# A change to a kernel

A Trainium2 kernel in raw Bass for eight cores. Each change is traced through the code before it is run; then its result is given, and at the end why.

## The inputs

From the reference program:

~~~python
kernel_name = 'mk_sandwich_d1_jaxref_1024_3c224f'
def setup_inputs(seed: int = 0):
    np.random.seed(seed)
    _w = jnp.asarray
    def _L0_attn_setup():
        import jax, jax.numpy as jnp
        import numpy as np
        D_MODEL = 1024
        NUM_HEADS = 16
        D_K = D_MODEL // NUM_HEADS
        key = jax.random.key(seed)
        ks = jax.random.split(key, 9)
        s = 1.0 / np.sqrt(D_MODEL)
        x = jax.random.normal(ks[0], (2, 2048, D_MODEL), dtype=jnp.float32)
        Wq = jax.random.uniform(ks[1], (D_MODEL, D_MODEL), jnp.float32, -s, s)
        bq = jax.random.uniform(ks[2], (D_MODEL,), jnp.float32, -s, s)
        Wk = jax.random.uniform(ks[3], (D_MODEL, D_MODEL), jnp.float32, -s, s)
        bk = jax.random.uniform(ks[4], (D_MODEL,), jnp.float32, -s, s)
        Wv = jax.random.uniform(ks[5], (D_MODEL, D_MODEL), jnp.float32, -s, s)
        bv = jax.random.uniform(ks[6], (D_MODEL,), jnp.float32, -s, s)
        Wo = jax.random.uniform(ks[7], (D_MODEL, D_MODEL), jnp.float32, -s, s)
        bo = jax.random.uniform(ks[8], (D_MODEL,), jnp.float32, -s, s)
        return {'x': x, 'Wq': Wq, 'bq': bq, 'Wk': Wk, 'bk': bk, 'Wv': Wv, 'bv': bv, 'Wo': Wo, 'bo': bo}
    _L0_attn_in = _L0_attn_setup()
    def _L0_ffn_setup():
        import jax, jax.numpy as jnp
        import numpy as np
        DIM = 1024
        HIDDEN = 3072
        SCALE = 1.0 / 127.0
        def _dequant(w_int, dtype):
            return w_int.astype(dtype) * jnp.asarray(SCALE, dtype)
        key = jax.random.key(seed)
        k_x, k_g, k_u, k_d = jax.random.split(key, 4)
        x = jax.random.normal(k_x, (4, 2048, DIM), dtype=jnp.float32)
        w_gate = jax.random.randint(k_g, (HIDDEN, DIM), -127, 128, dtype=jnp.int32)
        w_up = jax.random.randint(k_u, (HIDDEN, DIM), -127, 128, dtype=jnp.int32)
        w_down = jax.random.randint(k_d, (DIM, HIDDEN), -127, 128, dtype=jnp.int32)
        return {'x': x, 'w_gate': w_gate, 'w_up': w_up, 'w_down': w_down}
    _L0_ffn_in = _L0_ffn_setup()
    _d = {
        "L0_attn_x": _L0_attn_in["x"],
        "L0_attn_Wq": _L0_attn_in["Wq"],
        "L0_attn_bq": _L0_attn_in["bq"],
        "L0_attn_Wk": _L0_attn_in["Wk"],
        "L0_attn_bk": _L0_attn_in["bk"],
        "L0_attn_Wv": _L0_attn_in["Wv"],
        "L0_attn_bv": _L0_attn_in["bv"],
        "L0_attn_Wo": _L0_attn_in["Wo"],
        "L0_attn_bo": _L0_attn_in["bo"],
        "L0_ffn_w_gate": _L0_ffn_in["w_gate"],
        "L0_ffn_w_up": _L0_ffn_in["w_up"],
        "L0_ffn_w_down": _L0_ffn_in["w_down"],
    }
    _x0 = _d["L0_attn_x"]
    _d["L0_attn_x"] = jax.random.normal(jax.random.fold_in(jax.random.key(seed), 1), (32, 2048, 1024), dtype=_x0.dtype)
    del _x0
    return _d
~~~

## The kernel

This version passes the check below. Parts that the changes do not touch are left out, as marked.

~~~python
import contextlib
import numpy as np
import concourse.bass as bass
import concourse.mybir as mybir
from concourse.bass_utils import run_bass_kernel_spmd
F32 = mybir.dt.float32
BF16 = mybir.dt.bfloat16
I32 = mybir.dt.int32
AF = mybir.ActivationFunctionType
ALU = mybir.AluOpType
D = 1024
S = 2048
NSEQ = 4
FF = 3072
EPS = 1e-5
QSC = 1.0 / 127.0
NPAIR = 8
NHC = FF // 128
RING = 5
NST = 6
VW = 132
OW = 66
KVW = 2048 + 512 + 16 * VW
NGAP = 128
class Plan:
    def __init__(self, nseq):
        self.nblk = 4 * nseq
        self.items = []
        self.bank = {}
        self.bank_was = {}
        self.bank_now = {}
        self.lnb = {}
        self.lnb_was = {}
        self.lnb_now = {}
        self.of = {}
        self.of_was = {}
        self.of_now = {}
        self.st = {}
        self.st_was = {}
        self.st_now = {}
        self.ring_key = []
        self.ring_no = {}
        self.ring_was = {}
        self.stores_at = {}
        self.res_at = {}
        self.nk = 0
        self.nv = 0
        self.kno = {}
        self.vno = {}
    def add(self, *item):
        self.items.append(item)
        return item
    def take_bank(self, item, b):
        self.bank[item] = b
        self.bank_was[item] = self.bank_now.get(b)
        self.bank_now[b] = item
    def take_st(self, item):
        k = len(self.st) % NST
        self.st[item] = k
        self.st_was[item] = self.st_now.get(k)
        self.st_now[k] = item
def resident(kind, blk):
    return kind in "kvq" and blk <= 4
def make_plan(nseq):
    p = Plan(nseq)
    nblk = p.nblk
    npairs = nblk * NPAIR
    fill = {"banks": [6, 7, 4, 5, 0, 1, 2, 3], "i": 0}
    open_bank = [None]
    def next_bank():
        b = fill["banks"][fill["i"] % len(fill["banks"])]
        fill["i"] += 1
        return next_bank() if b == open_bank[0] else b
    tasks = []
    def pump(n):
        for _ in range(n):
            if not tasks:
                return
            task = tasks.pop(0)
            if next(task["gen"], None) is None:
                task["done"] = True
            else:
                tasks.insert(min(1, len(tasks)), task)
    def start_task(gen):
        task = {"gen": gen, "done": False}
        tasks.append(task)
        return task
    def advance(task):
        made = next(task["gen"], None)
        if made is None:
            task["done"] = True
            tasks.remove(task)
        return made != 0
    def ensure(task):
        while not task["done"]:
            assert advance(task), "a task waits for a tile that is still held"
    units_left = {}
    ring = {"loaded": 0, "released": 0, "free": [None] * RING}
    def load_units():
        while (ring["loaded"] < len(p.ring_key)
               and ring["loaded"] - ring["released"] < RING):
            n = ring["loaded"]
            p.ring_was[n] = ring["free"][n % RING]
            p.add("ring", n)
            ring["loaded"] += 1
    last_res = [None]
    def unit_done(key, item):
        if resident(key[0], key[1]):
            last_res[0] = item
            return
        units_left[key] -= 1
        if units_left[key] == 0:
            ring["free"][p.ring_no[key] % RING] = item
            ring["released"] += 1
            load_units()
    lnb_held = [False] * 3
    lnb_sets = {1: [0, 1, 2], 3: [1, 2]}
    def lnb_free(which):
        free = [sl for sl in lnb_sets[which] if not lnb_held[sl]]
        return free[0] if free else None
    def lnb_take(item, sl):
        lnb_held[sl] = True
        p.lnb[item] = sl
        p.lnb_was[item] = p.lnb_now.get(sl)
    def lnb_give(sl, item):
        lnb_held[sl] = False
        p.lnb_now[sl] = item
    def xin_load(n):
        if n < 4 * nblk:
            p.add("xin", n)
    ln1_tasks = {}
    def ln1_task(blk, t4):
        n = 4 * blk + t4
        if t4 >= 2:
            ensure(ln1_tasks[blk][t4 - 2])
        p.take_st(p.add("ln1a", n))
        yield 1
        while lnb_free(1) is None or (t4 > 0 and not ln1_tasks[blk][t4 - 1]["done"]):
            yield 0
        lnb_take(("ln1b", n), lnb_free(1))
        p.add("ln1b", n)
        xin_load(n + 2)
    def ln1_start(blk):
        for t4 in range(4):
            ln1_tasks[blk][t4] = start_task(ln1_task(blk, t4))
    def tr1(blk, t4):
        def go():
            ensure(ln1_tasks[blk][t4])
            item = ("tr1", 4 * blk + t4)
            p.take_bank(item, next_bank())
            p.add(*item)
            lnb_give(p.lnb[("ln1b", 4 * blk + t4)], item)
        return go, ()
    def kq(kind, blk, oc):
        key = (kind, blk, oc // 2)
        def go():
            item = (kind, blk, oc)
            p.take_bank(item, next_bank())
            unit_done(key, item)
            p.kno[item] = p.nk
            p.nk += 1
            p.add(*item)
        return go, (key,)
    def v(blk, n, t4):
        keys = (("v", blk, 2 * n), ("v", blk, 2 * n + 1))
        def go():
            item = ("v", blk, n, t4)
            p.take_bank(item, next_bank())
            for key in keys:
                unit_done(key, item)
            p.vno[item] = p.nv
            p.nv += 1
            p.add(*item)
        return go, keys
    of_task = [None] * 3
    of_busy = [False] * 3
    of_n = [0]
    def of_take(who):
        sl = of_n[0] % 3
        of_n[0] += 1
        while of_busy[sl]:
            assert advance(of_task[sl]), "a norm cannot go on"
        of_busy[sl] = True
        p.of[who] = sl
        p.of_was[who] = p.of_now.get(sl)
    def of_give(who):
        of_busy[p.of[who]] = False
        p.of_now[p.of[who]] = who
    lno_tasks = {}
    def xr_load(n):
        if n < 4 * nblk:
            p.add("xr", n)
# ... lines 193 to 209 left out
    def o(blk, t4, n):
        keys = (("o", blk, 2 * n), ("o", blk, 2 * n + 1))
        def go():
            item = ("o", blk, t4, n)
            p.take_bank(item, next_bank())
            for key in keys:
                unit_done(key, item)
            who = ("o", 4 * blk + t4)
            if n == 0:
                of_take(who)
            p.add(*item)
            if n == 1:
                lno_tasks[4 * blk + t4] = start_task(lno_task(blk, t4))
                of_task[p.of[who]] = lno_tasks[4 * blk + t4]
        return go, keys
    def tr3(blk, t4):
        def go():
            n = 4 * blk + t4
            ensure(lno_tasks[n])
            p.take_bank(("tr3", n), next_bank())
            p.add("tr3", n)
            lnb_give(p.lnb[("lno4", n)], ("tr3", n))
        return go, ()
    def gu(blk, hc, which):
        key = ("g", blk, hc)
        def go():
            item = ("gu"[which], blk, hc)
            p.take_bank(item, next_bank())
            unit_done(key, item)
            p.add(*item)
        return go, (key,)
    fin_tasks = {}
    def fin_task(blk, t4):
        n = 4 * blk + t4
        p.take_st(p.add("fin1", n))
        yield 1
        p.add("fin2", n)
        of_give(("f", n))
        yield 1
        p.add("fin3", n)
    def d(blk, t4):
        state = {}
        n4 = 4 * blk + t4
        def piece(n, third):
            def go():
                if third == 0:
                    state["b"] = next_bank()
                    p.take_bank(("d", n4, n), state["b"])
                    if n == 0:
                        if t4 >= 2:
                            ensure(fin_tasks[n4 - 2])
                        of_take(("f", n4))
                        p.add("xf", n4)
                open_bank[0] = state["b"] if third < 2 else None
                p.add("d", n4, n, third)
                if third == 2 and n == 1:
                    fin_tasks[n4] = start_task(fin_task(blk, t4))
                    of_task[p.of[("f", n4)]] = fin_tasks[n4]
            return go, ()
        return [piece(n, third) for n in range(2) for third in range(3)]
    def kv_load(P):
        if P < npairs:
            p.stores_at[P] = (p.nk, p.nv)
            p.add("kv", P)
    def tr_a(P):
        p.take_bank(("trA", P), next_bank())
        p.add("trA", P)
    def qk_step(i):
        p.add("qk", i)
    def pv_step(i):
        P = i // 8
        p.add("pv", i)
        if i % 8 == 7:
            kv_load(P + 2)
            p.add("epi", P)
    def t1_list(blk):
        ln1_tasks[blk] = [None] * 4
        return [tr1(blk, t4) for t4 in range(4)]
    def spread(into, extra, lo, hi):
        out = list(into)
        for k in reversed(range(len(extra))):
            out.insert(lo + (k + 1) * (hi - lo) // len(extra), extra[k])
        return out
    def k_list(blk):
        return [kq("k", blk, oc) for oc in range(8)]
    def q_list(blk):
        return [kq("q", blk, oc) for oc in range(8)]
    def v_list(blk):
        return [v(blk, n, t4) for n in range(2) for t4 in range(4)]
    def kv_list(blk):
        return [c for pair in zip(k_list(blk), v_list(blk)) for c in pair]
    pro = t1_list(0) + kv_list(0)
    for blk in range(1, 4):
        pro = spread(pro, t1_list(blk), len(pro) - 8, len(pro))
        if blk == 1:
            pro += q_list(0)
        pro += kv_list(blk)
    pro_end = q_list(1)
    phases = []
    for b in range(nblk):
        late = b >= nblk - 4
        place = {}
        def lay(chunks, g0, g1):
            for k, c in enumerate(chunks):
                place.setdefault(g0 + k * (g1 - g0) // len(chunks), []).append(c)
        gus = [gu(b - 1, hc, which) for hc in range(NHC) for which in range(2)] if b else []
        if b == 0:
            if nblk > 4:
                lay(t1_list(4), 2, 10)
                lay(k_list(4) + v_list(4) + q_list(4), 10, 80)
            lay(q_list(2) + q_list(3), 80, NGAP - 4)
        else:
            front = []
            dl = [d(b - 2, t) for t in range(4)] if b >= 2 else None
            t3 = [tr3(b - 1, t) for t in range(4)]
            if dl:
                front += dl[0]
            for t in range(4):
                front += [o(b - 1, t, n) for n in range(2)]
                if dl and t in (1, 2):
                    front += dl[1][3 * (t - 1):3 * t]
            rest = []
            if dl:
                rest += dl[2] + dl[3]
            if b + 4 < nblk:
                rest += k_list(b + 4) + v_list(b + 4) + q_list(b + 4)
            rest = spread(rest, t3, 4, len(rest)) if rest else t3
            nf = len(front)
            g1 = NGAP - len(gus)
            f0 = 0 if b >= 2 else 3
            lay(front, f0, nf + f0)
            if not late:
                lay(rest, nf, g1)
                lay(gus, g1, NGAP)
            else:
                lay(rest + gus, nf, NGAP)
        if 5 <= b + 5 < nblk:
            lay(t1_list(b + 5), 88, NGAP)
        phases.append(place)
    last = nblk - 1
    post = []
    for t in range(4):
        post += [o(last, t, n) for n in range(2)] + d(last - 1, t)
    post += [tr3(last, t) for t in range(4)]
    post += [gu(last, hc, which) for hc in range(NHC) for which in range(2)]
    for t in range(4):
        post += d(last, t)
    for chunks in [place[g] for place in phases for g in sorted(place)] + [post]:
        for _, keys in chunks:
            for key in keys:
                if resident(key[0], key[1]):
                    continue
                if key not in units_left:
                    units_left[key] = 0
                    p.ring_no[key] = len(p.ring_key)
                    p.ring_key.append(key)
                units_left[key] += 1
    xin_load(0)
# ... lines 368 to 376 left out
    for t4 in range(2):
        pro.pop(0)[0]()
        ensure(ln1_tasks[0][t4 + 2])
    for u in range(4):
        p.add("res", "q", u)
    for n, c in enumerate(pro):
        if n in (2, 30, 50):
            ln1_start(1 + (2, 30, 50).index(n))
        c[0]()
        pump(1)
    kv_load(0)
    kv_load(1)
    lnb_sets[1] = [0]
    if nblk > 4:
        ln1_start(4)
    for c in pro_end:
        c[0]()
        pump(1)
    for k in "kvq":
        for u in range(4):
            p.add("park", k, u)
    late_casts = ([("cast", "o", u) for u in range(4)] + [("cast", "g", u) for u in range(NHC)]
                  + [("castd", u) for u in range(12)])
    fill["banks"] = [6, 7]
    p.attn_was = [p.bank_now.get(b) for b in range(6)]
    late_tr = []
    qk_step(0)
    for b in range(nblk):
        for ss in range(64):
            i = 64 * b + ss
            if i + 1 < 64 * nblk:
                qk_step(i + 1)
            for part in range(2):
                if part == 1:
                    pv_step(i)
                gap = 2 * ss + part
                if gap == 76 and 5 <= b + 5 < nblk:
                    ln1_start(b + 5)
                if b == 0 and gap == 100:
                    load_units()
                    xr_load(0)
                    xr_load(1)
                if late_casts and (gap % 6 == 0 if b else gap < 4 or gap % 6 == 0):
                    item = late_casts.pop(0)
                    p.res_at[item] = last_res[0]
                    p.add(*item)
                if gap % 16 == 2 and i >= 8:
                    late_tr.append(i // 8 - 1)
                if late_tr and open_bank[0] is None:
                    tr_a(late_tr.pop(0))
                for c in phases[b].get(gap, []):
                    c[0]()
                pump(2)
    fill["banks"] = [6, 7, 0, 1, 2, 3]
    for b in range(4):
        p.bank_now[b] = ("scores", b // 2)
    tr_a(npairs - 1)
    for c in post:
        c[0]()
        pump(2)
    while tasks:
        pump(1)
    return p
COUNTS = {
    "tr1": {"fill": 1, "aev": 1}, "k": {"fill": 1, "aev": 1}, "q": {"fill": 1, "aev": 1},
    "v": {"fill": 1, "dev": 1}, "o": {"fill": 1, "dev": 1}, "tr3": {"fill": 1, "dev": 1},
    "g": {"fill": 1, "tanh": 1, "dev": 1}, "u": {"fill": 1, "dev": 1},
    "ln1a": {"bn": 2, "pool": 2}, "ln1b": {"ap": 1},
    "lno1": {"bn": 2, "pool": 3}, "lno2": {"x1": 1}, "lno3": {"bn": 2, "pool": 2},
    "lno4": {"ap": 1}, "fin1": {"bn": 2, "pool": 5}, "fin2": {"fin": 1}, "fin3": {"fin": 1},
    "epi": {"rec": 1, "epi": 1}, "trA": {"fill": 1, "dev": 1},
}
def tally(items):
    now = {}
    at = {}
    for item in items:
        counts = COUNTS.get(item[0], {})
        if item[0] == "d" and item[3] == 2:
            counts = {"fill": 1, "aev": 1}
        for name, n in counts.items():
            now[name] = now.get(name, 0) + n
            at[(name, item)] = now[name]
    return at
class Waits:
    def __init__(self, e):
        self.e = e
        self.seen = {}
    def wait_ge(self, sem, value):
        if self.seen.get(sem.name, 0) < value:
            self.e.wait_ge(sem, value)
            self.seen[sem.name] = value
def build_program(nseq=NSEQ):
    nblk = 4 * nseq
    plan = make_plan(nseq)
    items = plan.items
    at = tally(items)
    nc = bass.Bass("TRN2", target_bir_lowering=False)
    dram = lambda n, shp, d, kind="Internal": nc.dram_tensor(n, shp, d, kind=kind).ap()
    X = dram("x", [nseq * S, D], F32, "ExternalInput")
    OUT = dram("out", [nseq * S, D], F32, "ExternalOutput")
    WSRC = {k: dram("w" + k, [4, 128, 2048], F32, "ExternalInput") for k in "kqvo"}
    WGU = dram("wgu", [NHC, 128, 2048], I32, "ExternalInput")
    WDN = dram("wdn", [128, NHC * D], I32, "ExternalInput")
    BKT = dram("bkt", [128, 8], F32, "ExternalInput")
    BQT = dram("bqt", [128, 8], F32, "ExternalInput")
    BV = dram("bv", [1, D], F32, "ExternalInput")
    BO = dram("bo", [1, D], F32, "ExternalInput")
    WBF = {k: dram("w" + k + "_bf", [4, 128, 2048], BF16) for k in "kqvo"}
    WBF["g"] = dram("wgu_bf", [NHC, 128, 2048], BF16)
    KD = dram("k_d", [nseq * NPAIR, 128, S], BF16)
    VD = dram("v_d", [nseq * NPAIR, 128, 16 * VW], BF16)
    QD = dram("q_d", [nblk * NPAIR, 128, 512], BF16)
    X1D = dram("x1_d", [nseq * S, D], F32)
    es = contextlib.ExitStack()
    sb = lambda n, shp, d: es.enter_context(nc.sbuf_tensor(n, shp, d)).ap()
    sem = lambda n: es.enter_context(nc.semaphore(n))
    wd_t = sb("wd_t", [128, NHC * D], BF16)
    ring = sb("ring", [128, RING * 2048], BF16)
# ... lines 495 to 522 left out
    ps = es.enter_context(nc.psum_tensor("ps", [128, 4096], F32)).ap()
# ... lines 524 to 531 left out
    s_res = {(k, u): sem("res_%s%d" % (k, u)) for k in "kvq" for u in range(4)}
    s_cast = {(k, u): sem("cast_%s%d" % (k, u)) for k in "kvqo" for u in range(4)}
    s_cast.update({("g", u): sem("cast_g%d" % u) for u in range(NHC)})
    s_wd = [sem("wd_loaded%d" % u) for u in range(12)]
    s_ring = [sem("ring_loaded%d" % i) for i in range(RING)]
    s_xin = [sem("x_loaded%d" % i) for i in range(2)]
    s_xr = [sem("xr_loaded%d" % i) for i in range(2)]
# ... lines 539 to 543 left out
    s_kv = [sem("kv_loaded%d" % i) for i in range(2)]
    s_fill = sem("product_made")
    s_qk = sem("scores_made")
    s_pv = sem("values_summed")
    s_exp = sem("exp_made")
    s_aev = sem("act_evacuated")
    s_tanh = sem("tanh_made")
# ... lines 551 to 559 left out
    def wait_bank(w, item):
        was = plan.bank_was[item]
        if was is None:
            return
        if was[0] == "scores":
            w.wait_ge(s_exp, 128 * nblk - 1 + was[1])
        elif was[0] in dve_kinds:
            w.wait_ge(s_dev, at[("dev", was)])
        else:
            w.wait_ge(s_aev, at[("aev", was + (2,) if was[0] == "d" else was)])
    def wait_of(w, who):
        was = plan.of_was[who]
        if was is None:
            return
        if was[0] == "o":
            w.wait_ge(s_x1, at[("x1", ("lno2", was[1]))])
        else:
            w.wait_ge(s_fin, at[("fin", ("fin2", was[1]))])
    def wait_st(w, item):
        was = plan.st_was[item]
        if was is None:
            return
        if was[0] == "ln1a":
            w.wait_ge(s_ap, at[("ap", ("ln1b", was[1]))])
        elif was[0] == "lno1":
            w.wait_ge(s_pool, at[("pool", was)])
        elif was[0] == "lno3":
            w.wait_ge(s_ap, at[("ap", ("lno4", was[1]))])
        else:
            w.wait_ge(s_fin, at[("fin", ("fin3", was[1]))])
    def wait_unit(w, key):
        kind, blk, u = key
        if resident(kind, blk):
            w.wait_ge(s_res[(kind, u)], 16)
        else:
            n = plan.ring_no[key]
            w.wait_ge(s_ring[n % RING], 16 * (n // RING + 1))
    res_col = {"k": 0, "v": 4 * 2048, "q": 8 * 2048}
    def unit_ap(key):
        kind, blk, u = key
        if resident(kind, blk):
            c0 = res_col[kind] + u * 2048
            return wd_t[:, c0:c0 + 2048]
        s0 = (plan.ring_no[key] % RING) * 2048
        return ring[:, s0:s0 + 2048]
    def ln1_fm(blk):
        if 1 <= blk <= 3:
            return h_t[:, (blk - 1) * 4096:blk * 4096]
        return ln1_t
    def of_ap(who):
        sl = plan.of[who]
        return of_t[:, sl * D:(sl + 1) * D]
    stat = lambda item: mv[:, 2 * plan.st[item]:2 * plan.st[item] + 2]
    mean_of = lambda item: mv[:, 2 * plan.st[item]:2 * plan.st[item] + 1]
    var_of = lambda item: mv[:, 2 * plan.st[item] + 1:2 * plan.st[item] + 2]
    ve_of = lambda item: rs[:, 2 * plan.st[item]:2 * plan.st[item] + 1]
    rstd_of = lambda item: rs[:, 2 * plan.st[item] + 1:2 * plan.st[item] + 2]
    half = lambda t, n: t[:, (n % 2) * D:(n % 2 + 1) * D]
    def sync_program(e):
        w = Waits(e)
        e.dma_start(out=bkt, in_=BKT).then_inc(s_bk, 16)
        e.dma_start(out=bqt, in_=BQT).then_inc(s_bq, 16)
        for item in items:
            kind = item[0]
            if kind == "xin":
                n = item[1]
                if n >= 2:
                    w.wait_ge(s_ap, at[("ap", ("ln1b", n - 2))])
                e.dma_start(out=half(xin, n), in_=X[128 * n:128 * n + 128, :]).then_inc(
                    s_xin[n % 2], 16)
            elif kind == "park":
                _, k, u = item
                c0 = res_col[k] + u * 2048
                w.wait_ge(s_res[(k, u)], 16)
                e.dma_start(out=WBF[k][u], in_=wd_t[:, c0:c0 + 2048]).then_inc(
                    s_cast[(k, u)], 16)
            elif kind == "ring":
                n = item[1]
                k, _, u = plan.ring_key[n]
                if plan.ring_was[n] is not None:
                    w.wait_ge(s_fill, at[("fill", plan.ring_was[n])])
                w.wait_ge(s_cast[(k, u)], 16)
                sl = n % RING
                e.dma_start(out=ring[:, sl * 2048:(sl + 1) * 2048], in_=WBF[k][u]).then_inc(
                    s_ring[sl], 16)
            elif kind in ("k", "q"):
                _, blk, oc = item
                sl = plan.kno[item] % 2
                if kind == "k":
                    g = blk % 4
                    dst = KD[(blk // 4) * NPAIR + oc][:, g * 512:(g + 1) * 512]
                else:
                    dst = QD[blk * NPAIR + oc]
                w.wait_ge(s_aev, at[("aev", item)])
                e.dma_start(out=dst, in_=kst[:, sl * 512:(sl + 1) * 512]).then_inc(
                    s_kst[sl], 16)
            elif kind == "v":
                _, blk, n, t4 = item
                sl = plan.vno[item] % 2
                kt = 4 * (blk % 4) + t4
                p0 = (blk // 4) * NPAIR + 4 * n
# ... lines 661 to 664 left out
            elif kind == "kv":
                P = item[1]
# ... lines 667 to 705 left out
        for j in range(2):
            w.wait_ge(s_out[j], 16 * 2 * nblk)
    def tensor_program(e):
        w = Waits(e)
        def transposes(item, slot):
            b = plan.bank[item]
            for c in range(8):
                t = e.transpose(ps_bf[:, 1024 * b + 128 * c:1024 * b + 128 * (c + 1)],
                                lnb[:, slot * D + 128 * c:slot * D + 128 * (c + 1)], ident)
            t.then_inc(s_fill, 1)
        for item in items:
            kind = item[0]
# ... lines 718 to 726 left out
            elif kind in ("k", "q"):
# ... lines 728 to 733 left out
                for di in range(8):
                    o0 = (oc % 2) * 1024 + di * 128
                    t = e.matmul(bank(plan.bank[item]), u[:, o0:o0 + 128],
                                 fm[:, di * 512:(di + 1) * 512], start=(di == 0), stop=(di == 7))
                t.then_inc(s_fill, 1)
            elif kind == "v":
                _, blk, n, t4 = item
# ... lines 741 to 746 left out
                for di in range(8):
                    u, d0 = unit_ap(keys[di // 4]), (di % 4) * 512
                    t = e.matmul(bank(plan.bank[item]),
                                 fm[:, di * 512 + t4 * 128:di * 512 + (t4 + 1) * 128],
                                 u[:, d0:d0 + 512], start=(di == 0), stop=(di == 7))
                t.then_inc(s_fill, 1)
            elif kind == "o":
                _, blk, t4, n = item
# ... lines 755 to 759 left out
                for di in range(8):
                    u, d0 = unit_ap(keys[di // 4]), (di % 4) * 512
                    a0 = (blk % 2) * 4096 + di * 512 + t4 * 128
                    t = e.matmul(bank(plan.bank[item]), attn_t[:, a0:a0 + 128],
                                 u[:, d0:d0 + 512], start=(di == 0), stop=(di == 7))
                t.then_inc(s_fill, 1)
            elif kind in ("g", "u"):
                _, blk, hc = item
# ... lines 768 to 772 left out
                for di in range(8):
                    t = e.matmul(bank(plan.bank[item]), u[:, c0 + di * 128:c0 + di * 128 + 128],
                                 ln3_t[:, di * 512:(di + 1) * 512],
                                 start=(di == 0), stop=(di == 7))
                t.then_inc(s_fill, 1)
            elif kind == "d":
                _, n4, n, third = item
                blk, t4 = n4 // 4, n4 % 4
                if third == 0:
                    w.wait_ge(s_dev, at[("dev", ("u", blk, NHC - 1))])
                    for u in range(12):
                        w.wait_ge(s_wd[u], 16)
# ... lines 785 to 790 left out
                if third == 2:
                    t.then_inc(s_fill, 1)
            elif kind == "qk":
                i = item[1]
                P = i // 8
                base = (P % 2) * KVW
                w.wait_ge(s_kv[P % 2], 48 * (P // 2 + 1))
                for j in range(2):
                    kt = 2 * (i % 8) + j
                    if i >= 1:
                        w.wait_ge(s_exp, 2 * (i - 1) + j + 1)
                    else:
                        for b in (2 * j, 2 * j + 1):
                            was = plan.attn_was[b]
                            if was[0] in dve_kinds:
                                w.wait_ge(s_dev, at[("dev", was)])
                            else:
                                w.wait_ge(s_aev, at[("aev", was)])
                    for hd in range(2):
# ... lines 810 to 814 left out
            elif kind == "pv":
                i = item[1]
                P = i // 8
                base = (P % 2) * KVW + 2560
                for j in range(2):
                    kt = 2 * (i % 8) + j
                    sl = (2 * i + j) % 4
                    w.wait_ge(s_exp, 2 * i + j + 1)
                    if kt == 0 and P > 0:
                        w.wait_ge(s_epi, P)
                    for hd in range(2):
                        if kt == 0 and P == 0:
                            was = plan.attn_was[4 + hd]
                            if was[0] in dve_kinds:
                                w.wait_ge(s_dev, at[("dev", was)])
                            else:
                                w.wait_ge(s_aev, at[("aev", was)])
                        va = base + kt * VW + OW * hd
                        for qt in range(4):
                            e0 = sl * 1024 + hd * 512 + qt * 128
                            o0 = 2048 + 512 * hd + OW * qt
                            t = e.matmul(ps[:, o0:o0 + 65], e_t[:, e0:e0 + 128],
                                         kv_t[:, va:va + 65], start=(kt == 0 and qt == 0),
                                         stop=(kt == 15), skip_group_check=True)
                    t.then_inc(s_pv, 1)
            elif kind == "trA":
                P = item[1]
# ... lines 842 to 844 left out
                for qt in range(4):
                    c0 = (P % 2) * 512 + 128 * qt
                    t = e.transpose(ps_bf[:, 1024 * b + 128 * qt:1024 * b + 128 * (qt + 1)],
                                    at_t[:, c0:c0 + 128], ident)
                t.then_inc(s_fill, 1)
    def scalar_program(e):
        w = Waits(e)
        for item in items:
            kind = item[0]
            if kind == "tr1":
                n = item[1]
                blk, t4 = n // 4, n % 4
                b = plan.bank[item]
                w.wait_ge(s_fill, at[("fill", item)])
                if blk == 4:
                    w.wait_ge(s_fill, at[("fill", ("q", 0, 7))])
                elif blk > 4:
                    w.wait_ge(s_fill, at[("fill", ("q", blk - 1, 7))])
                e.activation(
                    ln1_fm(blk).rearrange("p (c t) -> p c t", t=512)[:, :, 128 * t4:128 * t4 + 128],
                    ps_bf[:, 1024 * b:1024 * (b + 1)].rearrange("p (c t) -> p c t", t=128),
                    AF.Copy).then_inc(s_aev, 1)
            elif kind in ("k", "q"):
                oc = item[2]
                m = plan.kno[item]
                sl = m % 2
                w.wait_ge(s_fill, at[("fill", item)])
                w.wait_ge(s_bk, 16)
                w.wait_ge(s_bq, 16)
                if m >= 2:
                    w.wait_ge(s_kst[sl], 16 * (m // 2))
                e.activation(kst[:, sl * 512:(sl + 1) * 512], bank(plan.bank[item]), AF.Identity,
                             bias=(bkt if kind == "k" else bqt)[:, oc:oc + 1]).then_inc(s_aev, 1)
            elif kind == "g":
                _, blk, hc = item
                sl = hc % 2
                w.wait_ge(s_fill, at[("fill", item)])
                was = ("u", blk, hc - 2) if hc >= 2 else ("u", blk - 1, NHC - 2 + hc)
                if ("dev", was) in at:
                    w.wait_ge(s_dev, at[("dev", was)])
                e.activation(th_t[:, sl * 512:(sl + 1) * 512], bank(plan.bank[item]), AF.Tanh,
                             scale=0.5 * QSC).then_inc(s_tanh, 1)
            elif kind == "d" and item[3] == 2:
                _, n4, n, _ = item
                w.wait_ge(s_fill, at[("fill", item)])
                wait_of(w, ("f", n4))
                e.activation(of_ap(("f", n4))[:, n * 512:(n + 1) * 512],
                             bank(plan.bank[item[:3]]), AF.Copy).then_inc(s_aev, 1)
            elif kind == "qk":
                i = item[1]
                for j in range(2):
# ... lines 896 to 899 left out
                    e.activation(e_t[:, sl * 1024:(sl + 1) * 1024],
                                 ps[:, 1024 * j:1024 * (j + 1)], AF.Exp,
                                 scale=0.125).then_inc(s_exp, 1)
    def vector_program(e):
        w = Waits(e)
        def statistics(item, src):
            k = plan.st[item]
            wait_st(w, item)
            e.bn_stats(bst[:, 12 * k:12 * k + 6], src[:, 0:512])
            e.bn_stats(bst[:, 12 * k + 6:12 * k + 12], src[:, 512:1024]).then_inc(s_bn, 1)
            w.wait_ge(s_bn, at[("bn", item)] - 1)
            e.bn_aggr(stat(item), bst[:, 12 * k:12 * k + 12].rearrange(
                "p (g x) -> p g x", x=6)).then_inc(s_bn, 1)
# ... lines 913 to 916 left out
        for item in items:
# ... lines 918 to 922 left out
            elif kind == "ln1b":
# ... lines 924 to 927 left out
                if plan.lnb_was[item] is not None:
                    w.wait_ge(s_fill, at[("fill", plan.lnb_was[item])])
                e.tensor_scalar(lnb[:, sl * D:(sl + 1) * D], half(xin, n), mean_of(st),
                                rstd_of(st), ALU.subtract, ALU.mult).then_inc(s_ap, 1)
            elif kind == "v":
                n = item[2]
                m = plan.vno[item]
                sl = m % 2
                w.wait_ge(s_fill, at[("fill", item)])
                w.wait_ge(s_bv, 16)
                w.wait_ge(s_const, 3)
# ... lines 939 to 945 left out
            elif kind == "o":
                _, blk, t4, n = item
                who = ("o", 4 * blk + t4)
                w.wait_ge(s_fill, at[("fill", item)])
                w.wait_ge(s_bo, 16)
                wait_of(w, who)
# ... lines 952 to 968 left out
            elif kind == "lno4":
# ... lines 970 to 973 left out
                if plan.lnb_was[item] is not None:
                    w.wait_ge(s_fill, at[("fill", plan.lnb_was[item])])
                e.tensor_scalar(lnb[:, sl * D:(sl + 1) * D], half(xr, n), mean_of(st),
                                rstd_of(st), ALU.subtract, ALU.mult).then_inc(s_ap, 1)
            elif kind == "tr3":
                n = item[1]
                blk, t4 = n // 4, n % 4
                b = plan.bank[item]
                w.wait_ge(s_fill, at[("fill", item)])
                if blk > 0:
                    w.wait_ge(s_fill, at[("fill", ("u", blk - 1, NHC - 1))])
                e.tensor_copy(
                    ln3_t.rearrange("p (c t) -> p c t", t=512)[:, :, 128 * t4:128 * t4 + 128],
# ... lines 987 to 994 left out
            elif kind == "u":
                _, blk, hc = item
                w.wait_ge(s_fill, at[("fill", item)])
                w.wait_ge(s_dev, at[("dev", ("g", blk, hc))])
                if blk == 0:
                    for b in range(1, 4):
                        w.wait_ge(s_fill, at[("fill", ("q", b, 7))])
                else:
                    w.wait_ge(s_fill, at[("fill", ("d", 4 * blk - 1, 1, 2))])
                sl = hc % 2
                e.scalar_tensor_tensor(h_t[:, hc * 512:(hc + 1) * 512],
                                       th_t[:, sl * 512:(sl + 1) * 512], 0.5 * QSC * QSC,
                                       bank(plan.bank[item]), ALU.mult, ALU.mult).then_inc(s_dev, 1)
            elif kind == "epi":
                P = item[1]
# ... lines 1010 to 1015 left out
                if P >= 2:
                    w.wait_ge(s_fill, at[("fill", ("trA", P - 2))])
                dst = at_t[:, (P % 2) * 512:(P % 2 + 1) * 512].rearrange(
                    "p (q h c) -> p h q c", h=2, c=64)
# ... lines 1020 to 1022 left out
            elif kind == "trA":
                P = item[1]
                blk, pr = P // NPAIR, P % NPAIR
                b = plan.bank[item]
                w.wait_ge(s_fill, at[("fill", item)])
                if blk >= 2:
                    w.wait_ge(s_fill, at[("fill", ("o", blk - 2, 3, 1))])
                a0 = (blk % 2) * 4096 + pr * 512
                e.tensor_copy(attn_t[:, a0:a0 + 512],
# ... lines 1032 to 1042 left out
            elif kind == "fin3":
                n = item[1]
                w.wait_ge(s_fin, at[("fin", ("fin2", n))])
                w.wait_ge(s_pool, at[("pool", ("fin1", n))])
                e.tensor_scalar(half(xf, n), half(xf, n), mean_of(("fin1", n)), None,
                                ALU.subtract).then_inc(s_fin, 1)
    def gpsimd_program(e):
        w = Waits(e)
        def rstd(item, scale, first):
            w.wait_ge(s_bn, at[("bn", item)])
            w.wait_ge(s_const, 2)
            e.tensor_scalar(ve_of(item), var_of(item), scale, EPS, ALU.mult,
                            ALU.add).then_inc(s_pool, 1)
            w.wait_ge(s_pool, first)
            e.tensor_tensor(rstd_of(item), ve_of(item), nhalf, ALU.pow).then_inc(s_pool, 1)
        e.iota(iot_p, [[0, 128]], channel_multiplier=1,
               allow_small_or_imprecise_dtypes=True).then_inc(s_iota, 1)
        e.iota(iot_c, [[1, 128]], channel_multiplier=0,
               allow_small_or_imprecise_dtypes=True).then_inc(s_iota, 1)
        for item in items:
            kind = item[0]
            if kind == "res":
                _, k, u = item
                c0 = res_col[k] + u * 2048
                e.dma_start(out=wd_t[:, c0:c0 + 2048], in_=WSRC[k][u]).then_inc(s_res[(k, u)], 16)
            elif kind == "vobias":
                e.dma_start(out=bvb, in_=BV.broadcast_to([128, D])).then_inc(s_bv, 16)
                e.dma_start(out=bob, in_=BO.broadcast_to([128, D])).then_inc(s_bo, 16)
            elif kind == "cast":
                _, k, u = item
                src = WGU[u] if k == "g" else WSRC[k][u]
                e.dma_start(out=WBF[k][u], in_=src).then_inc(s_cast[(k, u)], 16)
            elif kind == "castd":
                u = item[1]
                w.wait_ge(s_fill, at[("fill", plan.res_at[item])])
                for k in "kvq":
                    for i in range(4):
                        w.wait_ge(s_cast[(k, i)], 16)
                e.dma_start(out=wd_t[:, u * 2048:(u + 1) * 2048],
                            in_=WDN[:, u * 2048:(u + 1) * 2048]).then_inc(s_wd[u], 16)
            elif kind in ("ln1a", "lno3"):
                rstd(item, 1.0, at[("pool", item)] - 1)
            elif kind == "lno1":
                n = item[1]
                rstd(item, 1.0, at[("pool", item)] - 2)
                w.wait_ge(s_pool, at[("pool", item)] - 1)
                e.tensor_tensor(mrk[:, n % 16:n % 16 + 1], mean_of(item), rstd_of(item),
                                ALU.mult).then_inc(s_pool, 1)
            elif kind == "fin1":
                n = item[1]
                last = at[("pool", item)]
                rstd(item, QSC * QSC, last - 4)
                w.wait_ge(s_pool, last - 3)
                e.tensor_scalar(ve_of(item), rstd_of(item), QSC, None,
                                ALU.mult).then_inc(s_pool, 1)
                w.wait_ge(s_pool, last - 2)
# ... lines 1099 to 1112 left out
def host_maps(x, Wq, bq, Wk, bk, Wv, bv, Wo, bo, w_gate, w_up, w_down, ncores=8, nseq=NSEQ):
    f = lambda a: np.asarray(a, dtype=np.float32)
    c = np.ascontiguousarray
    def col_units(w):
        return c(f(w).reshape(8, 128, 4, 2, 128).transpose(2, 1, 3, 0, 4).reshape(4, 128, 2048))
    def row_units(w):
        return c(f(w).reshape(2, 4, 128, 2, 512).transpose(3, 0, 2, 1, 4).reshape(4, 128, 2048))
    g = np.asarray(w_gate, dtype=np.int32).reshape(NHC, 128, 8, 128).transpose(0, 3, 2, 1)
    u = np.asarray(w_up, dtype=np.int32).reshape(NHC, 128, 8, 128).transpose(0, 3, 2, 1)
    gu = c(np.stack([g, u], axis=2).reshape(NHC, 128, 2048))
    dn = c(np.asarray(w_down, dtype=np.int32).reshape(D, NHC, 128).transpose(2, 1, 0)
           .reshape(128, NHC * D))
    base = dict(
        wk=col_units(Wk), wq=col_units(Wq), wv=row_units(Wv), wo=row_units(Wo),
        wgu=gu, wdn=dn,
        bkt=c(f(bk).reshape(8, 128).T), bqt=c(f(bq).reshape(8, 128).T),
        bv=c(f(bv).reshape(1, D)), bo=c(f(bo).reshape(1, D)))
    x = f(x)
    maps = []
    for i in range(ncores):
        m = dict(base)
        m["x"] = c(x[nseq * i:nseq * (i + 1)].reshape(nseq * S, D))
        maps.append(m)
    return maps
_NC_CACHE = None
def kernel(L0_attn_x, L0_attn_Wq, L0_attn_bq, L0_attn_Wk, L0_attn_bk,
# ... lines 1139 to 1141 left out
    if _NC_CACHE is None:
        _NC_CACHE = build_program()
# ... lines 1144 to 1151 left out
~~~

## The check

Each version is built for the chip and then run in the instruction-level simulator with its race detector on. The run must end, and the outputs must be finite and agree with the reference within bounds. A version can fail by a data race, a semaphore race, a deadlock, NaN or inf, wrong values, a read of memory that it has not written, or a refusal by the build. The simulator fills memory that was never written with NaN and refuses most reads of bytes that still belong to an earlier tile.

## Change 1, to the kernel above

~~~diff
--- before.py
+++ after.py
@@ -41,8 +41,10 @@
         self.ring_key = []
         self.ring_no = {}
         self.ring_was = {}
+        self.ring_slot = {}
         self.stores_at = {}
         self.res_at = {}
+        self.cast_step = {}
         self.nk = 0
         self.nv = 0
         self.kno = {}
@@ -95,12 +97,13 @@
         while not task["done"]:
             assert advance(task), "a task waits for a tile that is still held"
     units_left = {}
-    ring = {"loaded": 0, "released": 0, "free": [None] * RING}
+    ring = {"loaded": 0, "free": [(sl, None) for sl in range(RING)], "uses": [0] * RING}
     def load_units():
-        while (ring["loaded"] < len(p.ring_key)
-               and ring["loaded"] - ring["released"] < RING):
+        while ring["loaded"] < len(p.ring_key) and ring["free"]:
             n = ring["loaded"]
-            p.ring_was[n] = ring["free"][n % RING]
+            sl, p.ring_was[n] = ring["free"].pop(0)
+            ring["uses"][sl] += 1
+            p.ring_slot[n] = (sl, ring["uses"][sl])
             p.add("ring", n)
             ring["loaded"] += 1
     last_res = [None]
@@ -108,10 +111,10 @@
         if resident(key[0], key[1]):
             last_res[0] = item
             return
+        assert p.ring_no[key] < ring["loaded"], "a unit is used before it is loaded"
         units_left[key] -= 1
         if units_left[key] == 0:
-            ring["free"][p.ring_no[key] % RING] = item
-            ring["released"] += 1
+            ring["free"].append((p.ring_slot[p.ring_no[key]][0], item))
             load_units()
     lnb_held = [False] * 3
     lnb_sets = {1: [0, 1, 2], 3: [1, 2]}
@@ -307,44 +310,39 @@
     pro_end = q_list(1)
     phases = []
     for b in range(nblk):
-        late = b >= nblk - 4
         place = {}
         def lay(chunks, g0, g1):
             for k, c in enumerate(chunks):
                 place.setdefault(g0 + k * (g1 - g0) // len(chunks), []).append(c)
-        gus = [gu(b - 1, hc, which) for hc in range(NHC) for which in range(2)] if b else []
         if b == 0:
-            if nblk > 4:
-                lay(t1_list(4), 2, 10)
-                lay(k_list(4) + v_list(4) + q_list(4), 10, 80)
+            lay(t1_list(4), 2, 10)
+            lay(k_list(4) + q_list(4) + v_list(4), 10, 80)
             lay(q_list(2) + q_list(3), 80, NGAP - 4)
         else:
-            front = []
-            dl = [d(b - 2, t) for t in range(4)] if b >= 2 else None
+            gus = [gu(b - 1, hc, which) for hc in range(NHC) for which in range(2)]
+            ol = [[o(b - 1, t, n) for n in range(2)] for t in range(4)]
             t3 = [tr3(b - 1, t) for t in range(4)]
-            if dl:
-                front += dl[0]
+            proj = k_list(b + 4) + q_list(b + 4) + v_list(b + 4) if b + 4 < nblk else []
+            for k, c in enumerate(proj):
+                place[4 * k] = [c]
+            free = [g for g in range(NGAP) if g not in place]
+            if b >= 2:
+                dl = [d(b - 2, t) for t in range(4)]
+                main = (dl[0] + ol[0] + dl[1][:3] + ol[1] + dl[1][3:] + ol[2] + dl[2][:3]
+                        + ol[3] + dl[2][3:] + dl[3])
+                lay_at = [free[k * len(free) // 80] for k in range(80)]
+            else:
+                main = ol[0] + ol[1] + ol[2] + ol[3]
+                lay_at = ([free[2 + 2 * k] for k in range(8)]
+                          + [free[24 + k * (len(free) - 24) // 48] for k in range(48)])
+            main = main + gus
+            for c, g in zip(main, lay_at):
+                place.setdefault(g, []).append(c)
             for t in range(4):
-                front += [o(b - 1, t, n) for n in range(2)]
-                if dl and t in (1, 2):
-                    front += dl[1][3 * (t - 1):3 * t]
-            rest = []
-            if dl:
-                rest += dl[2] + dl[3]
-            if b + 4 < nblk:
-                rest += k_list(b + 4) + v_list(b + 4) + q_list(b + 4)
-            rest = spread(rest, t3, 4, len(rest)) if rest else t3
-            nf = len(front)
-            g1 = NGAP - len(gus)
-            f0 = 0 if b >= 2 else 3
-            lay(front, f0, nf + f0)
-            if not late:
-                lay(rest, nf, g1)
-                lay(gus, g1, NGAP)
-            else:
-                lay(rest + gus, nf, NGAP)
+                g = lay_at[24 + 2 * t] if b >= 2 else free[16 + 2 * t]
+                place.setdefault(g, []).append(t3[t])
         if 5 <= b + 5 < nblk:
-            lay(t1_list(b + 5), 88, NGAP)
+            lay(t1_list(b + 5), 104, NGAP)
         phases.append(place)
     last = nblk - 1
     post = []
@@ -392,9 +390,7 @@
     for c in pro_end:
         c[0]()
         pump(1)
-    for k in "kvq":
-        for u in range(4):
-            p.add("park", k, u)
+    parks = [("park", k, u) for k in "kvq" for u in range(4)]
     late_casts = ([("cast", "o", u) for u in range(4)] + [("cast", "g", u) for u in range(NHC)]
                   + [("castd", u) for u in range(12)])
     fill["banks"] = [6, 7]
@@ -410,23 +406,26 @@
                 if part == 1:
                     pv_step(i)
                 gap = 2 * ss + part
-                if gap == 76 and 5 <= b + 5 < nblk:
+                if gap == 90 and 5 <= b + 5 < nblk:
                     ln1_start(b + 5)
-                if b == 0 and gap == 100:
+                if b == 0 and gap == 104:
                     load_units()
                     xr_load(0)
                     xr_load(1)
                 if late_casts and (gap % 6 == 0 if b else gap < 4 or gap % 6 == 0):
                     item = late_casts.pop(0)
                     p.res_at[item] = last_res[0]
+                    p.cast_step[item] = i
                     p.add(*item)
+                if parks and gap % 8 == 6:
+                    p.add(*parks.pop(0))
                 if gap % 16 == 2 and i >= 8:
                     late_tr.append(i // 8 - 1)
                 if late_tr and open_bank[0] is None:
                     tr_a(late_tr.pop(0))
                 for c in phases[b].get(gap, []):
                     c[0]()
-                pump(2)
+                pump(1)
     fill["banks"] = [6, 7, 0, 1, 2, 3]
     for b in range(4):
         p.bank_now[b] = ("scores", b // 2)
@@ -592,15 +591,15 @@
         if resident(kind, blk):
             w.wait_ge(s_res[(kind, u)], 16)
         else:
-            n = plan.ring_no[key]
-            w.wait_ge(s_ring[n % RING], 16 * (n // RING + 1))
+            sl, use = plan.ring_slot[plan.ring_no[key]]
+            w.wait_ge(s_ring[sl], 16 * use)
     res_col = {"k": 0, "v": 4 * 2048, "q": 8 * 2048}
     def unit_ap(key):
         kind, blk, u = key
         if resident(kind, blk):
             c0 = res_col[kind] + u * 2048
             return wd_t[:, c0:c0 + 2048]
-        s0 = (plan.ring_no[key] % RING) * 2048
+        s0 = plan.ring_slot[plan.ring_no[key]][0] * 2048
         return ring[:, s0:s0 + 2048]
     def ln1_fm(blk):
         if 1 <= blk <= 3:
@@ -639,7 +638,7 @@
                 if plan.ring_was[n] is not None:
                     w.wait_ge(s_fill, at[("fill", plan.ring_was[n])])
                 w.wait_ge(s_cast[(k, u)], 16)
-                sl = n % RING
+                sl = plan.ring_slot[n][0]
                 e.dma_start(out=ring[:, sl * 2048:(sl + 1) * 2048], in_=WBF[k][u]).then_inc(
                     s_ring[sl], 16)
             elif kind in ("k", "q"):
@@ -860,6 +859,7 @@
                     w.wait_ge(s_fill, at[("fill", ("q", 0, 7))])
                 elif blk > 4:
                     w.wait_ge(s_fill, at[("fill", ("q", blk - 1, 7))])
+                    w.wait_ge(s_fill, at[("fill", ("v", blk - 1, 1, 3))])
                 e.activation(
                     ln1_fm(blk).rearrange("p (c t) -> p c t", t=512)[:, :, 128 * t4:128 * t4 + 128],
                     ps_bf[:, 1024 * b:1024 * (b + 1)].rearrange("p (c t) -> p c t", t=128),
@@ -1071,9 +1071,12 @@
             elif kind == "cast":
                 _, k, u = item
                 src = WGU[u] if k == "g" else WSRC[k][u]
+                if plan.cast_step[item] > 0:
+                    w.wait_ge(s_exp, 2 * plan.cast_step[item])
                 e.dma_start(out=WBF[k][u], in_=src).then_inc(s_cast[(k, u)], 16)
             elif kind == "castd":
                 u = item[1]
+                w.wait_ge(s_exp, 2 * plan.cast_step[item])
                 w.wait_ge(s_fill, at[("fill", plan.res_at[item])])
                 for k in "kvq":
                     for i in range(4):
~~~

### Trace

**Step 1. The hunks.**
- `Plan`: new dicts `ring_slot`, `cast_step`.
- `load_units`/`unit_done`: ring slots come from a FIFO free list instead of `n % RING`; a build assert is added.
- `phases`: projections reordered k, q, v and placed at gaps 0, 4, …, 92; `d`, `o`, `g`/`u` interleaved in the free gaps; `tr3` and `tr1` moved.
- `park` items spread over block 0; `ln1_start` at gap 90, first `load_units` at 104; `pump(2)` becomes `pump(1)`.
- `wait_unit`, `unit_ap`, ring load: use `ring_slot`; touch `ring`, `s_ring`.
- `tr1`: extra `s_fill` wait on `("v", blk - 1, 1, 3)`.
- `cast`/`castd`: extra `s_exp` wait on the GPSIMD queue.

**Step 2. Ring slots and semaphores.** Can a reader see the wrong load? At gap 104 the free list gives slots 0..4, each use 1, so `16 * use` is 16. On release, `ring["free"].append((p.ring_slot[...][0], item))` passes slot and last reader together, and the load waits `s_fill` for that reader. The reader itself waited for the earlier load's full 16, so two loads on one `s_ring[sl]` are never in flight together, which is the hazard the Trainium skill's DMA page warns of when two DMAs share a semaphore. `unit_ap` and the DMA destination read the same `ring_slot`. Consistent.

**Step 3. Does the assert fire, with RING = 5?** The `o` units hold four slots from `ol[0]` to `ol[3]`; `v` needs two at once.
- b = 1: `free` is 1, 2, 3, 5, 6, 7, …; `ol` runs at gaps 3, 6, 9, 11, 14, 17, 19, 22. Keys go k0, o0..o3, then k1 at gap 8. k0 is released at gap 4, so its slot takes k1. Peak is 4 + 1 = 5.
- b ≥ 2 with projections: 32 non-gu chunks plus 48 make 80; `free` has 128 − 24 = 104. `ol[3]` ends at index 22, `free[28]`, gap 38. `v` starts at gap 64, so o and v do not meet; v (2) with g (1) needs 3.
- b ≥ 12: no projections; o peaks at 4.

Keys load in first-use order, so a key next in order is always loaded while at most four earlier units are held. Prefetch cannot take a slot out of order. The assert stays quiet.

**Step 4. `ln1_t` overwrite.** The reads now end with v rather than q. `tr1(blk)` for blk > 4 waits both q(blk−1, 7) and `("v", blk - 1, 1, 3)`. Matmuls complete in program order by the Trainium skill's TensorE page, so the last v fill also covers k. v's last chunk is at gap 92 (about 77 in block 0), before `tr1` at 104, so the wait refers back. For blk 4, q(0,7) follows all of `kv_list(0)` in `pro`. Closed by `tr1`'s own `s_fill` wait for its transposes, which PE makes after these reads; the added wait names an earlier fill.

**Step 5. K/V loads against late v stores.** `stores_at[P] = (p.nk, p.nv)` counts only stores placed by then. Sequence 1 first needs P = 32, loaded at the pv of P = 30: i = 247, ss = 55, gap 111 of block 3. v(7) ends at gap 92 there. The count includes it. For P = 8, q(1) is in `pro_end`; for P = 16, q(2) is in block 0. The sync wait lines for `kv` are left out, but the counts passed are complete.

**Step 6. trA before o.** Is block b−1's last transpose placed before `o(b-1)` reads it? It joins `late_tr` at gap 2. For b ≥ 2, `d` pieces fall at gaps 1, 2, 3, 5, 7, 9; the bank is open at the checks of gaps 2 and 3, closed by the piece at 3, so `tr_a` runs at gap 4. First `o` is at gap 10. In late blocks pieces are at 0, 1, 3, 4, 6, 8: `tr_a` again at 4 ahead of that gap's chunk, `o` at 9. For b = 1 `tr_a` is at 2, `o` at 3. In plan order throughout. Each of the three d pieces of a group is closed before `o` begins, and projections between them skip `open_bank`.

**Step 7. h_t and ln3_t.** gus begin at index 32, after `dl[3]` ends at 31; `u` waits `("d", 4 * blk - 1, 1, 2)`, which is earlier. `tr3` sits at indices 24, 26, 28, 30, before gus; for b = 1 at gaps 22, 25, 27, 30 with gus from `free[24]`, gap 33. `t3[0]` at gap 22 is appended after `ol[3]`'s last chunk, whose own task is not needed for it. `tr3` waits the prior block's last `u`. No forward reference.

**Step 8. Output slots `of` (three).** Order per block: f0, o0, f1, o1, o2, f2, o3, f3. Each take needs the third one back: o1←f0, o2←o0, f2←f1, o3←o1, f3←o2. `dl[1][3:]` precedes `dl[2][:3]`, so f1 is complete and `of_task` set. The next block's f0, o0, f1 need f2, o3, f3, all finished. No assertion visible.

**Step 9. Fewer pumps: tasks and `mv` slots.** Could `ln1_task` t4 = 3 reach `ensure` on a blocked task 1? At gap 90 the list is t0..t3 and reinsertion at position 1 alternates the front two. t0 finishes; t1 and t2 then alternate, with t3 third and untouched until `tr1` at 104 returns `lnb` 0. t1 completes, and then t3 may run. `tr1` at 104, 110, 116, 122 ensures each in turn.
Held stat slots: ln1a(1) and ln1a(2) stay open, with no d or o placed at gaps 90–104. In the front part, lno4(2) may wait for `tr3(0)`; the take between lno3(2) and lno4(2) is likely lno1(3) alone, under NST = 6. A seventh outstanding take would self-block VectorE, since `wait_st` could then name a later item; none is found. `lno_task` is left out, so its exact yields are not established.

**Step 10. Parks and casts.** Parks land at gaps 6, 14, …, 94, before the first ring load at 104 on the same in-order sync stream; ring loads wait `s_cast`. `castd` writes `wd_t` after all twelve park completions and `res_at`. Late casts: 25 positions in block 0 take o0..3 and g0..20; block 1 takes g21..23 at gaps 0, 6, 12, castd at 18..84. By then the last resident reader is q(3,7). d in block 2 waits `s_wd`.

**Step 11. GPSIMD held by `s_exp`.** The cast at step i waits 2·i, meaning exps of steps 0..i−1. `qk(i-1)` and all it waits on were planned before this item, while the GPSIMD work queued after the cast serves later items. Example: castd at b = 1, gap 18, i = 73 waits 146; steps up to 72 give exactly 146. No cycle. SBUF size is unchanged.

**Step 12. Forecast.** No printed line yields a fault. The riskiest new access is `tr1` overwriting `ln1_t` after the reordered v reads, closed by `tr1`'s own `s_fill` wait; the residual risk is a stat-slot or `lnb` hold inside the unseen `lno_task` under slower pumping, which would be an assertion or hang. A pass is expected.

Verdict before the run: it passes the check (chance of passing: 83 in 100).

### Result

The version passed the check. It also gave the right result on a Trainium2 chip.

## Why change 1 passed

A near version deadlocked:

~~~text
DeadlockException: Deadlock detected!
simulate(): machine quiescent with 5 timeline(s) still parked — deadlock:
  Core 0: DVE waits for PE, PE waits for SP, SP waits for DVE.
  Core 0: DVE is stuck at I-44089 (EventSemaphore, just before kernel.py:943): product_made (Sem191) is 267 and must be >= 268. PE I-9062 (Matmult, kernel.py:748) would add 1, but comes 9 instructions after I-9053, where PE is stuck; 1396 more instructions would add to it.
[cut]
~~~

From that version to this one:

~~~diff
--- before.py
+++ after.py
@@ -112,4 +112,5 @@
             last_res[0] = item
             return
+        assert p.ring_no[key] < ring["loaded"], "a unit is used before it is loaded"
         units_left[key] -= 1
         if units_left[key] == 0:
@@ -316,5 +317,5 @@
         if b == 0:
             lay(t1_list(4), 2, 10)
-            lay(k_list(4) + v_list(4) + q_list(4), 10, 80)
+            lay(k_list(4) + q_list(4) + v_list(4), 10, 80)
             lay(q_list(2) + q_list(3), 80, NGAP - 4)
         else:
@@ -322,5 +323,5 @@
             ol = [[o(b - 1, t, n) for n in range(2)] for t in range(4)]
             t3 = [tr3(b - 1, t) for t in range(4)]
-            proj = k_list(b + 4) + v_list(b + 4) + q_list(b + 4) if b + 4 < nblk else []
+            proj = k_list(b + 4) + q_list(b + 4) + v_list(b + 4) if b + 4 < nblk else []
             for k, c in enumerate(proj):
                 place[4 * k] = [c]
@@ -330,9 +331,7 @@
                 main = (dl[0] + ol[0] + dl[1][:3] + ol[1] + dl[1][3:] + ol[2] + dl[2][:3]
                         + ol[3] + dl[2][3:] + dl[3])
-                n0 = len(main) - 1
                 lay_at = [free[k * len(free) // 80] for k in range(80)]
             else:
                 main = ol[0] + ol[1] + ol[2] + ol[3]
-                n0 = len(main) + 4
                 lay_at = ([free[2 + 2 * k] for k in range(8)]
                           + [free[24 + k * (len(free) - 24) // 48] for k in range(48)])
@@ -341,5 +340,6 @@
                 place.setdefault(g, []).append(c)
             for t in range(4):
-                place.setdefault(lay_at[min(n0, len(main) - 48) - 7 + 2 * t], []).append(t3[t])
+                g = lay_at[24 + 2 * t] if b >= 2 else free[16 + 2 * t]
+                place.setdefault(g, []).append(t3[t])
         if 5 <= b + 5 < nblk:
             lay(t1_list(b + 5), 104, NGAP)
@@ -426,5 +426,5 @@
                 for c in phases[b].get(gap, []):
                     c[0]()
-                pump(2)
+                pump(1)
     fill["banks"] = [6, 7, 0, 1, 2, 3]
     for b in range(4):
@@ -860,4 +860,5 @@
                 elif blk > 4:
                     w.wait_ge(s_fill, at[("fill", ("q", blk - 1, 7))])
+                    w.wait_ge(s_fill, at[("fill", ("v", blk - 1, 1, 3))])
                 e.activation(
                     ln1_fm(blk).rearrange("p (c t) -> p c t", t=512)[:, :, 128 * t4:128 * t4 + 128],
~~~

The tightest place is the ring: five slots, while `o` holds four units and `v` needs two at once. In blocks with `d`, `o` and projections, the last `o` chunk is at gap 38. The new order `k_list + q_list + v_list` puts `q` at gaps 32 to 60, one unit at a time, and `v` at 64 to 92, so the demand peaks at 4 + 1.

The near version put `v` at gap 32. The four `o` units were held until gaps 37 and 38, so 4 + 2 exceeded `RING`. The second `v` unit's `ring` item was planned after the `v` item. PE then waits for SP's load; SP, going through `items` in order, first meets that `v` item's store, which waits for DVE; DVE waits for the `v` product. That is the printed cycle.

A recount agrees: 96 fills before the gaps, 55 in block 0, 96 in block 1 and 20 in block 2 up to gap 32 make 267, so 268 is block 2's first `v`. The store's wait is in left-out lines, so that link is likely. The deciding rule, five slots loaded in first-use order and SP following the plan, comes from the code. The added assert would refuse such a plan at build.

The trace in hindsight. The forecast was right. Step 3 decided it: it compared held `o` units with the two that `v` needs, found the last `o` at gap 38 against `v` at 64, and counted a peak of 5. Step 5 leaves the `kv` wait lines unseen, step 9 rests on the left-out `lno_task` and a search of stat slots that found nothing, and step 2 presumes that the left-out matmul lines call `wait_unit`. The pass shows that this plan builds without an assertion and runs without a hang, which settles step 9's doubt for this schedule.

To carry over. When a reordering interleaves work that holds several ring slots with work needing two at once, add up the units held at each gap against the ring size. Then check that each load is planned before its use and before any item the loading queue must wait on that needs that load.
